# A change to a kernel

A Trainium2 kernel in Tile for eight cores. Each change is traced through the code before it is run; then its result is given, and at the end why.

## The inputs

From the reference program:

~~~python
kernel_name = 'mk_xattn_ffn_d1_seqx_r4_e16a37'
~~~

The reference program's inputs, by name, type and shape, before any split over the cores:

~~~text
x: bfloat16 [128, 128, 256]
ctx_1024: bfloat16 [128, 128, 256]
L0_xattn_wq_w: bfloat16 [256, 256]
L0_xattn_wq_b: bfloat16 [256]
L0_xattn_wk_w: bfloat16 [256, 256]
L0_xattn_wk_b: bfloat16 [256]
L0_xattn_wv_w: bfloat16 [256, 256]
L0_xattn_wv_b: bfloat16 [256]
L0_xattn_wo_w: bfloat16 [256, 256]
L0_xattn_wo_b: bfloat16 [256]
L0_ffn_Wg: bfloat16 [8, 256]
L0_ffn_ln_scale: bfloat16 [8, 256]
L0_ffn_ln_bias: bfloat16 [8, 256]
L0_ffn_W1: bfloat16 [8, 256, 64]
L0_ffn_b1: bfloat16 [8, 64]
L0_ffn_W2: bfloat16 [8, 64, 256]
L0_ffn_b2: bfloat16 [8, 256]
~~~

## The kernel

This version passes the check below.

~~~python
from concourse import mybir
from concourse.bass import MemoryType
from concourse.libnrt import PhysicalAddress, get_dma_mask_from_physical, logical_to_physical_core_id
BF = mybir.dt.bfloat16
F32 = mybir.dt.float32
EN = mybir.EngineType
ALU = mybir.AluOpType
ACTF = mybir.ActivationFunctionType
AX = mybir.AxisListType
C8 = ("core_a", "core_b", "hbm")
EPS = 1e-5
BIG = 1e30
SAFE_LO, SAFE_HI = 1e-30, 1e30
PRE = "L0_xattn_"
FF = "L0_ffn_"
def input_shard_spec():
    return {"x": (C8, None, None), "ctx_1024": (C8, None, None)}
def kernel(tc, ins, outs):
    nc = tc.nc
    out = outs[0]
    x_d, c_d = ins["x"], ins["ctx_1024"]
    V, S, T, G = nc.vector, nc.scalar, nc.tensor, nc.gpsimd
    NG, GB = 8, 2
    GT = GB * 128
    NB = NG * GB
    UN = [(GB * g, GB) for g in range(NG)]
    SN = UN[:-2] + [(n, 1) for n in range(NB - 4, NB)]
    from contextlib import ExitStack
    with ExitStack() as es:
        cp = es.enter_context(tc.sbuf_pool(name="const", bufs=1))
        wp = es.enter_context(tc.sbuf_pool(name="work", bufs=2))
        ps = es.enter_context(tc.tile_pool(name="psS", bufs=1, space=MemoryType.PSUM))
        po_p = es.enter_context(tc.tile_pool(name="psO", bufs=1, space=MemoryType.PSUM))
        pm = es.enter_context(tc.tile_pool(name="psM", bufs=3, space=MemoryType.PSUM))
        def mm_tile(shape, dt=F32):
            return pm.tile(shape, dt, tag="M", name="pm")
        xg = [cp.tile([128, GB, 256], BF, name=f"x{g}") for g in range(NG)]
        cTs = [cp.tile([128, 2, GT], BF, name=f"cT{g}") for g in range(NG)]
        wts = {n: cp.tile([128, 2, 256], BF, name=n + "T") for n in ("wk", "wq", "wv", "wo")}
        def load_x(g, eng):
            eng.dma_start(out=xg[g][:], in_=x_d[GB * g : GB * g + GB].rearrange("b t d -> t b d"))
        def load_c(g):
            nc.sync.dma_start_transpose(out=cTs[g][:], in_=c_d[GB * g : GB * g + GB].rearrange("b t d -> (b t) d"))
        def load_w(n):
            nc.sync.dma_start_transpose(out=wts[n][:], in_=ins[f"{PRE}{n}_w"][:, :])
        w1n = cp.tile([128, 2, 8, 64], BF, name="w1n")
        w2n = cp.tile([128, 4, 256], BF, name="w2n")
        sA = cp.tile([128, 256], BF, name="sA")
        sB = cp.tile([128, 256], BF, name="sB")
        b2p = cp.tile([128, 256], BF, name="b2p")
        bqc = cp.tile([128, 2], BF, name="bqc")
        bvc = cp.tile([128, 2], BF, name="bvc")
        bor = cp.tile([1, 256], BF, name="bor")
        b1r = cp.tile([1, 512], BF, name="b1r")
        load_x(0, nc.sync)
        nc.scalar.dma_start(out=bqc[:], in_=ins[PRE + "wq_b"].rearrange("(k p) -> p k", p=128))
        load_x(1, nc.scalar)
        nc.scalar.dma_start(out=bvc[:], in_=ins[PRE + "wv_b"].rearrange("(k p) -> p k", p=128))
        load_x(2, nc.scalar)
        load_c(0)
        for n in ("wk", "wq", "wv"):
            load_w(n)
        load_w("wo")
        nc.sync.dma_start(out=bor[:], in_=ins[PRE + "wo_b"].rearrange("(o d) -> o d", o=1))
        load_c(1)
        for k in range(2):
            nc.sync.dma_start(out=w1n[:, k], in_=ins[FF + "W1"][:, 128 * k : 128 * k + 128, :].rearrange("e p h -> p e h"))
        ident = cp.tile([128, 128], BF, name="ident")
        G.memset(ident[:], 0.0)
        G.affine_select(out=ident[:], in_=ident[:], pattern=[[-1, 128]], compare_op=ALU.not_equal,
                        fill=1.0, base=0, channel_multiplier=1)
        zz = cp.tile([128, 512], BF, name="zz")
        V.memset(zz[:], 0.0)
        ones = cp.tile([128, 128], BF, name="ones")
        V.memset(ones[:], 1.0)
        warm = cp.tile([1, 2], F32, name="warm")
        G.memset(warm[:], 0.0)
        S.activation(out=warm[:, 1:2], in_=warm[:, 0:1], func=ACTF.Exp)
        V.memset(sA[:], 0.0)
        V.memset(sB[:], 0.0)
        V.memset(b2p[:], 0.0)
        nc.sync.dma_start(out=sA[0:8, :], in_=ins[FF + "ln_bias"][:, :])
        nc.sync.dma_start(out=sB[0:8, :], in_=ins[FF + "ln_scale"][:, :])
        nc.sync.dma_start(out=sB[32:40, :], in_=ins[FF + "Wg"][:, :])
        nc.sync.dma_start(out=b2p[0:8, :], in_=ins[FF + "b2"][:, :])
        nc.sync.dma_start(out=b1r[:], in_=ins[FF + "b1"].rearrange("(o e) h -> o (e h)", o=1))
        for g in range(2, NG):
            load_c(g)
            if g + 1 < NG:
                load_x(g + 1, nc.sync)
            if g == 3:
                nc.sync.dma_start(out=w2n[:], in_=ins[FF + "W2"].rearrange("e h d -> (e h) d").rearrange("(k p) d -> p k d", p=128))
        mhalf = cp.tile([128, GB], F32, name="mhalf")
        G.memset(mhalf[:], -0.5)
        bot = cp.tile([128, 1], F32, name="bot")
        for j in range(4):
            G.memset(bot[32 * j : 32 * j + 32, :], 1.0)
            G.memset(bot[32 * j : 32 * j + 16, :], 0.0)
        desc = cp.tile([128, GB, 8], F32, name="desc")
        G.iota(desc[:], pattern=[[0, GB], [-1, 8]], base=8, channel_multiplier=0,
               allow_small_or_imprecise_dtypes=True)
        onesr = cp.tile([1, 128], BF, name="onesr")
        G.memset(onesr[:], 1.0)
        selr = cp.tile([1, 128], BF, name="selr")
        G.memset(selr[:], 0.0)
        G.memset(selr[:, 0:8], 1.0)
        mskw = cp.tile([128, 512], F32, name="mskw")
        va = [cp.tile([128, GB, 16, 17], BF, name=f"va{i}") for i in range(4)]
        for t in va:
            V.memset(t[:, :, :, 16:17], 1.0)
        ohx = [cp.tile([128, GB, 128], BF, name=f"ohx{i}") for i in range(3)]
        for t in ohx:
            V.memset(t[:], 0.0)
        kT, qT, qo, xTs, xns, xres = {}, {}, {}, {}, {}, {}
        x1, ans, pts, pos, anTs, xhs, mvs, rss, hTs, oTs, obs, hids = {}, {}, {}, {}, {}, {}, {}, {}, {}, {}, {}, {}
        bqf = cp.tile([128, 2], F32, name="bqf")
        rec = cp.tile([128, NB, 16], F32, name="rec")
        bo = cp.tile([128, 256], F32, name="bo")
        lnT = cp.tile([128, 2, 2, 128], BF, name="lnT")
        w1s = cp.tile([128, 2, 8, 64], BF, name="w1s")
        em = cp.tile([128, 512], BF, name="em")
        def copy(eng, **kw):
            (S.copy if eng is S else V.tensor_copy)(**kw)
        def trans(src, dst, eng, nb=GB):
            pt = mm_tile([128, 2, nb * 128], BF)
            for kk in range(2):
                for b in range(nb):
                    T.transpose(pt[:, kk, b * 128 : (b + 1) * 128], src[:, b, kk * 128 : (kk + 1) * 128], ident[:])
            copy(eng, out=dst[:], in_=pt[:])
        bvb = cp.tile([128, 2, 128], BF, name="bvb")
        def prep_o():
            pb = mm_tile([128, 256])
            for k in range(2):
                T.matmul(pb[:], lhsT=bvb[:, k, :], rhs=wts["wo"][:, k, :], start=k == 0, stop=False)
            T.matmul(pb[:], lhsT=onesr[:], rhs=bor[:], start=False, stop=True)
            S.copy(out=bo[:], in_=pb[:])
        def prep_m():
            mv3 = mskw[:].rearrange("p (e h) -> p e h", e=8)
            G.memset(mskw[:], 0.0)
            G.affine_select(out=mv3, in_=mv3, pattern=[[-1, 8], [0, 64]], compare_op=ALU.not_equal,
                            fill=-BIG, base=-8, channel_multiplier=1)
        def prep_f1():
            pt = mm_tile([128, 2, 2, 128], BF)
            for k in range(2):
                T.transpose(pt[:, 0, k, :], sA[:, k * 128 : (k + 1) * 128], ident[:])
                T.transpose(pt[:, 1, k, :], sB[:, k * 128 : (k + 1) * 128], ident[:])
            S.copy(out=lnT[:], in_=pt[:])
            for k in range(2):
                G.tensor_tensor(out=w1s[:, k], in0=w1n[:, k], in1=lnT[:, 1, k, 0:8].unsqueeze(2).to_broadcast([128, 8, 64]), op=ALU.mult)
        def prep_f2():
            pr = mm_tile([128, 512])
            for k in range(2):
                T.matmul(pr[:], lhsT=lnT[:, 0, k, :], rhs=w1n[:, k].rearrange("p e h -> p (e h)"), start=k == 0, stop=False)
            T.matmul(pr[:], lhsT=selr[:], rhs=b1r[:], start=False, stop=True)
            V.tensor_tensor(out=em[:], in0=pr[:], in1=mskw[:], op=ALU.add)
        def stats(key, src, nb):
            st = wp.tile([128, nb, 6], F32, name=f"st{nb}")
            mvs[key] = wp.tile([128, nb, 2], F32, name=f"mv{nb}", bufs=6)
            for b in range(nb):
                V.bn_stats(out=st[:, b, :], in_=src[:, b, :])
            for b in range(nb):
                V.bn_aggr(out=mvs[key][:, b, :], in_=st[:, b, :])
        def rstd(key, double, nb, eng=G):
            rs = rss[key] = wp.tile([128, nb], F32, name=f"rs{nb}", bufs=6)
            s1, s2 = (1.0 + EPS, EPS * EPS) if double else (1.0, EPS)
            eng.tensor_scalar(out=rs[:], in0=mvs[key][:, :, 1], scalar1=s1, scalar2=s2, op0=ALU.mult, op1=ALU.add)
            G.tensor_tensor(out=rs[:], in0=rs[:], in1=mhalf[:, 0:nb], op=ALU.pow)
        def apply(key, src, dst, eng, nb):
            for b in range(nb):
                eng.tensor_scalar(out=dst[:, b, :], in0=src[:, b, :], scalar1=mvs[key][:, b, 0:1], scalar2=rss[key][:, b : b + 1],
                                  op0=ALU.subtract, op1=ALU.mult)
        def A_st(g, eng=G):
            stats(("a", g), xg[g], GB)
            rstd(("a", g), False, GB, eng)
        def A_ap(g, eng):
            xns[g] = wp.tile([128, GB, 256], BF, name="xn", bufs=4)
            apply(("a", g), xg[g], xns[g], eng, GB)
        def A_ln(g, eng):
            A_st(g)
            A_ap(g, eng)
        pks = {}
        def A_k(g, m):
            if m == 0:
                kT[g] = wp.tile([128, 2, GT], BF, name="kT", bufs=3)
                pks[g] = mm_tile([128, 2, GT])
            for k in range(2):
                T.matmul(pks[g][:, m], lhsT=wts["wk"][:, k, m * 128 : (m + 1) * 128], rhs=cTs[g][:, k, :], start=k == 0, stop=k == 1)
            if m == 1:
                S.copy(out=kT[g][:], in_=pks[g][:])
        def A_xt(g, eng):
            xTs[g] = wp.tile([128, 2, GT], BF, name="xT", bufs=3)
            trans(xns[g], xTs[g], eng)
        def A_q(g):
            qT[g] = wp.tile([128, 2, GT], BF, name="qT", bufs=3)
            qo[g] = wp.tile([128, 2, GT], BF, name="qo", bufs=3)
            pq = mm_tile([128, 2, GT])
            for m in range(2):
                for k in range(2):
                    T.matmul(pq[:, m], lhsT=wts["wq"][:, k, m * 128 : (m + 1) * 128], rhs=xTs[g][:, k, :], start=k == 0, stop=k == 1)
            V.tensor_tensor(out=qT[g][:], in0=pq[:], in1=bqf[:].unsqueeze(2).to_broadcast([128, 2, GT]), op=ALU.add)
            V.tensor_scalar(out=qo[g][:], in0=qT[g][:], scalar1=bot[:], scalar2=None, op0=ALU.mult)
        def A_v(g):
            pv = mm_tile([128, 2, 256])
            for b in range(GB):
                for k in range(2):
                    T.matmul(pv[:, b, :], lhsT=cTs[g][:, k, b * 128 : (b + 1) * 128], rhs=wts["wv"][:, k, :], start=k == 0, stop=k == 1)
            S.copy(out=va[g % 4][:, :, :, 0:16], in_=pv[:].rearrange("p b (h d) -> p b h d", h=16))
        def mkres(g):
            xres[g] = wp.tile([128, GB, 256], F32, name="xres", bufs=3)
            G.tensor_tensor(out=xres[g][:], in0=xg[g][:], in1=bo[:].unsqueeze(1).to_broadcast([128, GB, 256]), op=ALU.add)
        def scores(r):
            n, hx = divmod(r, 2)
            g, b = divmod(n, GB)
            bs = slice(b * 128, (b + 1) * 128)
            sp = ps.tile([128, 2, 4, 128], F32, tag=f"S{hx}", name="sp")
            for w in range(4 if r in (29, 30) else 2 if r < 6 else 1):
                T.matmul(sp[:, 0, w], lhsT=zz[:, 0:128], rhs=zz[:, 0:128], start=True, stop=True)
            for m in range(2):
                for p in range(2):
                    for i in range(2):
                        j = 2 * hx + i
                        rw = slice(32 * j, 32 * j + (32 if p else 16))
                        q = qo[g] if p else qT[g]
                        T.matmul(sp[:, i, 2 * m + p, :], lhsT=kT[g][rw, m, bs], rhs=q[rw, m, bs], start=True, stop=True,
                                 tile_position=(32 * j, 0))
            pts[r] = wp.tile([128, 2, 4, 128], BF, name="pt", bufs=3)
            S.activation(out=pts[r][:], in_=sp[:], func=ACTF.Exp, scale=0.25)
        def av(r):
            n, hx = divmod(r, 2)
            g, b = divmod(n, GB)
            if hx == 0:
                pos[n] = po_p.tile([128, 16, 17], F32, tag="O", name="po")
            for si in range(2):
                for mp in range(4):
                    h = (mp // 2) * 8 + 2 * (2 * hx + si) + mp % 2
                    T.matmul(pos[n][:, h, :], lhsT=pts[r][:, si, mp, :], rhs=va[g % 4][:, b, h, :], start=True, stop=True)
            if hx == 1:
                u, i = unit[n]
                if i == 0:
                    ans[u] = wp.tile([128, UN[u][1], 256], BF, name=f"an{UN[u][1]}")
                rb = rec[:, n, :]
                V.reciprocal(out=rb, in_=pos[n][:, :, 16])
                V.tensor_tensor(out=ans[u][:, i, :].rearrange("p (h d) -> p h d", h=16), in0=pos[n][:, :, 0:16],
                                in1=rb.unsqueeze(2).to_broadcast([128, 16, 16]), op=ALU.mult)
        unit = {n0 + i: (u, i) for u, (n0, nb) in enumerate(UN) for i in range(nb)}
        def W_t(u, eng=V):
            nb = UN[u][1]
            anTs[u] = wp.tile([128, 2, nb * 128], BF, name=f"anT{nb}")
            trans(ans[u], anTs[u], eng, nb)
        def W_o(u):
            n0, nb = UN[u]
            x1[u] = wp.tile([128, nb, 256], BF, name=f"x1{nb}", bufs=8 if nb == GB else 2)
            pw = mm_tile([128, nb, 256])
            for b in range(nb):
                for k in range(2):
                    T.matmul(pw[:, b, :], lhsT=anTs[u][:, k, b * 128 : (b + 1) * 128], rhs=wts["wo"][:, k, :], start=k == 0, stop=k == 1)
            i = n0 % GB
            V.tensor_tensor(out=x1[u][:], in0=pw[:], in1=xres[n0 // GB][:, i : i + nb, :], op=ALU.add)
        def W_s(u, eng=G):
            nb = UN[u][1]
            stats(("w", u), x1[u], nb)
            rstd(("w", u), True, nb, eng)
        def W_a(u):
            nb = UN[u][1]
            xhs[u] = wp.tile([128, nb, 256], BF, name=f"xh{nb}")
            apply(("w", u), x1[u], xhs[u], V, nb)
        def W_h(u, eng=V):
            nb = UN[u][1]
            hTs[u] = wp.tile([128, 2, nb * 128], BF, name=f"hT{nb}", bufs=6 if nb == GB else 2)
            trans(xhs[u], hTs[u], eng, nb)
        pls = {}
        def W_r(u, part=None):
            nb = UN[u][1]
            if part == 1:
                return W_pick(u, pls[u])
            pl = pls[u] = mm_tile([128, nb, 8])
            for b in range(nb):
                for k in range(2):
                    T.matmul(pl[:, b, :], lhsT=hTs[u][:, k, b * 128 : (b + 1) * 128], rhs=lnT[:, 1, k, 32:40], start=k == 0, stop=k == 1)
            if part is None:
                W_pick(u, pl)
        def W_pick(u, pl):
            nb = UN[u][1]
            mx = wp.tile([128, nb], F32, name=f"mx{nb}")
            eq = wp.tile([128, nb, 8], F32, name=f"eq{nb}")
            V.tensor_reduce(out=mx[:], in_=pl[:], axis=AX.X, op=ALU.max)
            V.tensor_tensor(out=eq[:], in0=pl[:], in1=mx[:].unsqueeze(2).to_broadcast([128, nb, 8]), op=ALU.is_ge)
            V.tensor_tensor(out=eq[:], in0=eq[:], in1=desc[:, 0:nb, :], op=ALU.mult)
            V.tensor_reduce(out=mx[:], in_=eq[:], axis=AX.X, op=ALU.max)
            ox = ohx[u % 3]
            for o, op in ((0, ALU.is_equal), (8, ALU.not_equal)):
                V.tensor_tensor(out=ox[:, 0:nb, o : o + 8], in0=eq[:], in1=mx[:].unsqueeze(2).to_broadcast([128, nb, 8]), op=op)
        def W_x(u, eng=V):
            nb = UN[u][1]
            po = mm_tile([128, nb * 128], BF)
            for b in range(nb):
                T.transpose(po[:, b * 128 : (b + 1) * 128], ohx[u % 3][:, b], ident[:])
            oTs[u] = wp.tile([128, nb * 128], BF, name=f"oT{nb}", bufs=6 if nb == GB else 2)
            copy(eng, out=oTs[u][:], in_=po[:])
        nf = [0]
        phs = {}
        def F1(u, part=None, mts=range(4)):
            nt = UN[u][1] * 128
            ts = slice(0, nt) if part is None else slice(part * 128, part * 128 + 128)
            if mts[0] == 0:
                if part in (None, 0):
                    hids[u] = wp.tile([128, 4, nt], BF, name=f"hid{nt}", bufs=3)
                phs[u] = ps.tile([128, 4, ts.stop - ts.start], F32, tag=f"S{nf[0] % 2}", name="ph")
                nf[0] += 1
            for mt in mts:
                T.matmul(phs[u][:, mt, :], lhsT=em[:, mt * 128 : (mt + 1) * 128], rhs=oTs[u][:, ts], start=True, stop=False)
                for k in range(2):
                    T.matmul(phs[u][:, mt, :], lhsT=w1s[:, k].rearrange("p e h -> p (e h)")[:, mt * 128 : (mt + 1) * 128],
                             rhs=hTs[u][:, k, ts], start=False, stop=k == 1)
            if mts[-1] == 3:
                S.activation(out=hids[u][:, :, ts], in_=phs[u][:], func=ACTF.Gelu)
        pfs = {}
        onpe = set()
        def F2(u, b, ship=None, pe=False):
            n = UN[u][0] + b
            k = next(k for k, (n0, nb) in enumerate(SN) if n0 <= n < n0 + nb)
            n0, nb = SN[k]
            i = n - n0
            if i == 0:
                pfs[k] = mm_tile([128, nb, 256])
            bs = slice(b * 128, (b + 1) * 128)
            T.matmul(pfs[k][:, i, :], lhsT=oTs[u][:, bs], rhs=b2p[:], start=True, stop=False)
            for kt in range(4):
                T.matmul(pfs[k][:, i, :], lhsT=hids[u][:, kt, bs], rhs=w2n[:, kt, :], start=False, stop=kt == 3 and not pe)
            if pe:
                onpe.add(k)
                T.matmul(pfs[k][:, i, :], lhsT=ident[:], rhs=x1[u][:, b, :], start=False, stop=True)
            if i == nb - 1:
                if ship is hold:
                    return
                finish(k, ship)
        def hold(k):
            pass
        def finish(k, ship=None):
            n0, nb = SN[k]
            u = unit[n0][0]
            obs[k] = wp.tile([128, nb, 256], BF, name=f"ob{nb}", bufs=8 if nb == GB else 4)
            o = n0 - UN[u][0]
            if k in onpe:
                S.copy(out=obs[k][:], in_=pfs[k][:])
                onpe.discard(k)
            else:
                V.tensor_tensor(out=obs[k][:], in0=pfs[k][:], in1=x1[u][:, o : o + nb, :], op=ALU.add)
            (ship or send)(k)
        big = cp.tile([128, 7, NB, 256], BF, name="big")
        again = nc.dram_tensor("again", [128, 7, NB, 256], BF)
        flag = cp.tile([128, 1], F32, name="flag")
        flags = cp.tile([128, 8, 1], F32, name="flags")
        low = cp.tile([128, 1], F32, name="low")
        lowi = cp.tile([128, 1], mybir.dt.int32, name="lowi")
        whole = cp.tile([128, NB, 256], BF, name="whole")
        es.enter_context(nc.named_scope("main"))
        ccs = []
        def open_exchange():
            ccs.append(es.enter_context(tc.collective(replica_groups=[list(range(8))], shared_outs=[big[:], again[:], flags[:]],
                                                      sems=len(SN) + 2 + LATE)))
        LATE = len(SN)
        ok = cp.tile([128, NB * 16], F32, name="ok")
        okb = cp.tile([128, NB * 16], BF, name="okb")
        def check():
            r2 = rec[:].rearrange("p n h -> p (n h)")
            G.tensor_scalar(out=ok[:], in0=r2, scalar1=SAFE_LO, scalar2=None, op0=ALU.is_ge)
            G.tensor_scalar(out=okb[:], in0=r2, scalar1=SAFE_HI, scalar2=None, op0=ALU.is_le)
            G.tensor_tensor(out=okb[:], in0=okb[:], in1=ok[:], op=ALU.mult)
        def check_send():
            pc = mm_tile([128, NB * 16])
            T.matmul(pc[:], lhsT=ones[:], rhs=okb[:], start=True, stop=True)
            V.tensor_reduce(out=flag[:], in_=pc[:], axis=AX.X, op=ALU.min)
            ccs[0].remote_dma_broadcast_einops(flags[:], flag[:], remote_sem=ccs[0].sems[len(SN)], repeat="R p f -> S p R f")
            ccs[0].wait_inc(ccs[0].sems[len(SN)], 16, acquire=[flags[:]])
        def check_end():
            V.tensor_reduce(out=low[:], in_=flags[:].rearrange("p r f -> p (r f)"), axis=AX.X, op=ALU.min)
            V.tensor_copy(out=lowi[:], in_=low[:])
        def safe_scores(r):
            n, hx = divmod(r, 2)
            g, b = divmod(n, GB)
            bs = slice(b * 128, (b + 1) * 128)
            sp = ps.tile([128, 2, 4, 128], F32, tag=f"S{hx}", name="sp")
            for m in range(2):
                for p in range(2):
                    for i in range(2):
                        j = 2 * hx + i
                        rw = slice(32 * j, 32 * j + (32 if p else 16))
                        q = qo[g] if p else qT[g]
                        T.matmul(sp[:, i, 2 * m + p, :], lhsT=q[rw, m, bs], rhs=kT[g][rw, m, bs], start=True, stop=True,
                                 tile_position=(32 * j, 0))
            top = wp.tile([128, 8], F32, name="top")
            dif = wp.tile([128, 8, 128], F32, name="dif", bufs=1)
            pn = wp.tile([128, 8, 128], BF, name="pn", bufs=1)
            s8 = sp[:].rearrange("p i c s -> p (i c) s")
            V.tensor_reduce(out=top[:], in_=s8, axis=AX.X, op=ALU.max)
            V.tensor_tensor(out=dif[:], in0=s8, in1=top[:].unsqueeze(2).to_broadcast([128, 8, 128]), op=ALU.subtract)
            S.activation(out=pn[:], in_=dif[:], func=ACTF.Exp, scale=0.25)
            pt = mm_tile([128, 8, 128], BF)
            for i in range(8):
                T.transpose(pt[:, i, :], pn[:, i, :], ident[:])
            pts[r] = wp.tile([128, 2, 4, 128], BF, name="pt", bufs=3)
            V.tensor_copy(out=pts[r][:], in_=pt[:].rearrange("p (i c) t -> p i c t", i=2))
        def redo():
            for g in range(NG):
                A_ln(g, V)
                A_k(g, 0)
                A_k(g, 1)
                A_xt(g, V)
                A_q(g)
                A_v(g)
                mkres(g)
                for r in range(4 * g, 4 * g + 4):
                    safe_scores(r)
                    av(r)
                for stage in (W_t, W_o, W_s, W_a, W_h, W_r, W_x, F1):
                    stage(g)
                for b in range(GB):
                    F2(g, b, resend)
        def resend(k):
            n0, nb = SN[k]
            V.tensor_copy(out=whole[:, n0 : n0 + nb, :], in_=obs[k][:])
            if k < len(SN) - 1:
                return
            cc = ccs[0]
            sem = cc.sems[len(SN) + 1]
            for arm in tc.SwitchCoreId([EN.Pool, EN.SP]):
                r = arm.logical % 8
                base = arm.logical - r
                if r == 0:
                    tot = 0
                    for rr in range(1, 8):
                        pp = logical_to_physical_core_id(base + rr, arm.node_id_4, trn_type="TRN2")
                        tot += bin(get_dma_mask_from_physical(pp, arm.pa.phys)).count("1")
                    nc.sync.dma_start(out=out[0:NB].rearrange("b t d -> t b d"), in_=whole[:])
                    cc.wait_inc(sem, tot, acquire=[again[:]])
                    for rr in range(1, 8):
                        nc.sync.dma_start(out=out[NB * rr : NB * rr + NB].rearrange("b t d -> t b d"), in_=again[:, rr - 1])
                else:
                    tp = logical_to_physical_core_id(base, arm.node_id_4, trn_type="TRN2")
                    pa = PhysicalAddress.from_phys(tp, node_id=arm.node_id_4)
                    cc.remote_dma(again[:, r - 1], whole[:], remote_sem=sem, pid=pa.pnc, routing_id=pa.rid,
                                  dma_engine_mask=get_dma_mask_from_physical(arm.pa.phys, tp))
        def send(u):
            cc = ccs[0]
            n0, nb = SN[u]
            gs = slice(n0, n0 + nb)
            for arm in tc.SwitchCoreId([EN.Pool, EN.SP]):
                r = arm.logical % 8
                base = arm.logical - r
                if r == 0:
                    tot = 0
                    for rr in range(1, 8):
                        pp = logical_to_physical_core_id(base + rr, arm.node_id_4, trn_type="TRN2")
                        tot += bin(get_dma_mask_from_physical(pp, arm.pa.phys)).count("1")
                    if u == 0:
                        cc.wait_entry_barrier(synchronizes=[big[:]])
                    nc.sync.dma_start(out=out[gs].rearrange("b t d -> t b d"), in_=obs[u][:])
                    cc.wait_inc(cc.sems[u], tot, acquire=[big[:, :, gs, :]])
                    rest = out[NB:].rearrange("(r b) t d -> t r b d", b=NB)
                    for b in range(n0, n0 + nb):
                        nc.sync.dma_start(out=rest[:, :, b, :], in_=big[:, :, b, :])
                else:
                    tp = logical_to_physical_core_id(base, arm.node_id_4, trn_type="TRN2")
                    pa = PhysicalAddress.from_phys(tp, node_id=arm.node_id_4)
                    mask = get_dma_mask_from_physical(arm.pa.phys, tp)
                    late = u - (len(SN) - LATE)
                    own = [cc.sems[len(SN) + 2 + i] for i in range(LATE)]
                    cc.remote_dma(big[:, r - 1, gs, :], obs[u][:], remote_sem=cc.sems[u], pid=pa.pnc, routing_id=pa.rid,
                                  dma_engine_mask=mask, local_sem=own[late] if late >= 0 else None)
                    if late == LATE - 1:
                        for i in range(LATE):
                            cc.wait_inc(own[i], bin(mask).count("1"), acquire_for_writing=[obs[len(SN) - LATE + i][:]],
                                        block_collective=True)
        def dummy(k):
            dm = mm_tile([128, 512])
            for _ in range(k):
                T.matmul(dm[:], lhsT=zz[:, 0:128], rhs=zz[:], start=True, stop=True)
        NR = 2 * NB
        plan = {r: [] for r in range(NR + 1)}
        post = {r: [] for r in range(NR + 1)}
        def at(r, fn, *args, where=plan, pri=1):
            where[min(max(r, 0), NR)].append((pri, fn, args))
        def do(lst):
            for _, fn, args in sorted(lst, key=lambda e: e[0]):
                fn(*args)
        FPH = {21: (0, 1, 2), 29: (3, 4)}
        for g in range(NG):
            q = 4 * g
            if g == 0:
                at(0, A_v, 0, pri=-2)
            else:
                at(q - 5, A_xt, g, S)
                at(q - 3, A_q, g, pri=-1)
                at(q - 4, A_k, g, 0)
                at(q - 4, A_k, g, 1)
                at(q - 1, A_v, g)
            at(q + 3, mkres, g)
            if g + 2 < NG:
                at(q - 1, A_ln, g + 2, G if g else V, where=post)
            if g == NG - 2:
                at(q + 5, W_t, g, pri=0)
                at(q + 5, W_o, g, where=post)
                at(q + 5, W_s, g, where=post)
                at(q + 6, W_a, g, where=post)
            elif g < NG - 1:
                e = g == NG - 3
                at(q + 5, W_t, g, S, pri=0)
                at(q + 6, W_o, g, where=post)
                at(q + 6, W_s, g, where=post)
                at(q + 8, W_a, g, where=post)
                at(q + (9 if e else 10), W_h, g, pri=0 if e else 2)
                if e:
                    at(q + 9, W_r, g, where=post, pri=2)
                    at(q + 11, W_x, g, pri=1.5)
                else:
                    at(q + 11, W_r, g, pri=2)
                    if g not in (2, 4):
                        at(q + 13, W_x, g, pri=1.5)
        at(12, open_exchange, where=post)
        at(1, prep_o)
        at(3, prep_f1)
        at(5, prep_f2)
        for r0, us in FPH.items():
            for j, u in enumerate(us):
                for b in range(GB):
                    if (u, b) == (4, 1):
                        at(31, F2, u, b, None, True, pri=1)
                    elif (u, b) == (4, 0):
                        at(30, F2, u, b, None, True, pri=3)
                    else:
                        at(r0 if u == 0 else r0 + 2 * j + b - (len(us) > 2), F2, u, b, None, u == 4, pri=3)
        with tc.manual_schedule(engines={EN.PE, EN.Activation, EN.DVE, EN.Pool}):
            dummy(9)
            A_st(0, V)
            A_ap(0, V)
            A_st(1, V)
            A_xt(0, V)
            A_k(0, 0)
            A_k(0, 1)
            V.tensor_copy(out=bqf[:], in_=bqc[:])
            A_q(0)
            A_ap(1, V)
            V.tensor_copy(out=bvb[:], in_=bvc[:].unsqueeze(2).to_broadcast([128, 2, 128]))
            dummy(2)
            prep_m()
            for r in range(NR):
                if r in FPH:
                    nf[0] = 1
                    F1(FPH[r][0])
                    W_x(FPH[r][-1])
                    for u in FPH[r][1:]:
                        F1(u)
                    do([e for e in plan[r] if e[0] < 3])
                    plan[r] = [e for e in plan[r] if e[0] >= 3]
                scores(r)
                do(plan[r])
                if r:
                    av(r - 1)
                do(post[r])
            S.activation(out=warm[:, 1:2], in_=warm[:, 0:1], func=ACTF.Gelu)
            nf[0] = 0
            av(NR - 1)
            check()
            W_h(6)
            F1(5, 0)
            W_t(7)
            W_r(6, 0)
            F1(5, 1, (0, 1))
            W_r(6, 1)
            W_o(7)
            F1(5, 1, (2, 3))
            W_s(7, V)
            F2(5, 0, None, True)
            W_x(6, S)
            check_send()
            F2(5, 1, None, True)
            F1(6, 0)
            F1(6, 1)
            W_a(7)
            W_h(7)
            F2(6, 0, None, True)
            W_r(7)
            F2(6, 1, None, True)
            W_x(7)
            F1(7, 0)
            F1(7, 1)
            F2(7, 0, None, True)
            F2(7, 1)
            check_end()
        safe = nc.values_load(lowi[0:1, 0:1], min_val=0, max_val=128)
        with tc.If(safe != 128):
            redo()
~~~

## The check

Each version is built for the chip and then run in the instruction-level simulator with its race detector on. The run must end, and the outputs must be finite and agree with the reference within bounds. A version can fail by a data race, a semaphore race, a deadlock, NaN or inf, wrong values, a read of memory that it has not written, or a refusal by the build. The simulator fills memory that was never written with NaN and refuses most reads of bytes that still belong to an earlier tile. Tile gives a tile its slot at its first write; tiles of one tag take their slots in the order in which the code first writes them, while other ready work may be reordered; a deadlock over slots is found when the kernel is built.

## Change 1, to the kernel above

~~~diff
--- before.py
+++ after.py
@@ -215,14 +215,12 @@
             sp = ps.tile([128, 2, 4, 128], F32, tag=f"S{hx}", name="sp")
             for w in range(4 if r in (29, 30) else 2 if r < 6 else 1):
                 T.matmul(sp[:, 0, w], lhsT=zz[:, 0:128], rhs=zz[:, 0:128], start=True, stop=True)
-            for m in range(2):
-                for p in range(2):
-                    for i in range(2):
-                        j = 2 * hx + i
-                        rw = slice(32 * j, 32 * j + (32 if p else 16))
-                        q = qo[g] if p else qT[g]
-                        T.matmul(sp[:, i, 2 * m + p, :], lhsT=kT[g][rw, m, bs], rhs=q[rw, m, bs], start=True, stop=True,
-                                 tile_position=(32 * j, 0))
+            for p in range(2):
+                for j in range(4):
+                    rw = slice(32 * j, 32 * j + (32 if p else 16))
+                    q = qo[g] if p else qT[g]
+                    T.matmul(sp[:, j % 2, 2 * (j // 2) + p, :], lhsT=kT[g][rw, hx, bs], rhs=q[rw, hx, bs], start=True, stop=True,
+                             tile_position=(32 * j, 0))
             pts[r] = wp.tile([128, 2, 4, 128], BF, name="pt", bufs=3)
             S.activation(out=pts[r][:], in_=sp[:], func=ACTF.Exp, scale=0.25)
         def av(r):
@@ -232,7 +230,7 @@
                 pos[n] = po_p.tile([128, 16, 17], F32, tag="O", name="po")
             for si in range(2):
                 for mp in range(4):
-                    h = (mp // 2) * 8 + 2 * (2 * hx + si) + mp % 2
+                    h = hx * 8 + 2 * (2 * (mp // 2) + si) + mp % 2
                     T.matmul(pos[n][:, h, :], lhsT=pts[r][:, si, mp, :], rhs=va[g % 4][:, b, h, :], start=True, stop=True)
             if hx == 1:
                 u, i = unit[n]
@@ -381,14 +379,12 @@
             g, b = divmod(n, GB)
             bs = slice(b * 128, (b + 1) * 128)
             sp = ps.tile([128, 2, 4, 128], F32, tag=f"S{hx}", name="sp")
-            for m in range(2):
-                for p in range(2):
-                    for i in range(2):
-                        j = 2 * hx + i
-                        rw = slice(32 * j, 32 * j + (32 if p else 16))
-                        q = qo[g] if p else qT[g]
-                        T.matmul(sp[:, i, 2 * m + p, :], lhsT=q[rw, m, bs], rhs=kT[g][rw, m, bs], start=True, stop=True,
-                                 tile_position=(32 * j, 0))
+            for p in range(2):
+                for j in range(4):
+                    rw = slice(32 * j, 32 * j + (32 if p else 16))
+                    q = qo[g] if p else qT[g]
+                    T.matmul(sp[:, j % 2, 2 * (j // 2) + p, :], lhsT=q[rw, hx, bs], rhs=kT[g][rw, hx, bs], start=True, stop=True,
+                             tile_position=(32 * j, 0))
             top = wp.tile([128, 8], F32, name="top")
             dif = wp.tile([128, 8, 128], F32, name="dif", bufs=1)
             pn = wp.tile([128, 8, 128], BF, name="pn", bufs=1)
~~~

### Trace

1. The hunks, in order.
 - `scores`: the loops `m, p, i` become `p, j`. The half index `m` becomes `hx`, and `j` runs over 0..3 instead of `2 * hx + i`. The output slot becomes `sp[:, j % 2, 2 * (j // 2) + p, :]`. It touches PSUM tags S0 and S1, and reads `kT`, `qT` and `qo`.
 - `av`: the head formula becomes `hx * 8 + 2 * (2 * (mp // 2) + si) + mp % 2`. It touches the index into `pos[n]` and `va`.
 - `safe_scores`: the same loop change with the operands swapped, inside `redo`.
 - No semaphore, pool, tag, shape or buffer count changes.

2. Banks of `sp`. The tile is `[128, 2, 4, 128]` F32. One index of the second dimension covers 4 * 128 * 4 = 2048 bytes, which is exactly one PSUM bank. So `sp[:, 0]` is one bank and `sp[:, 1]` the next. S0 and S1 take two banks each, O takes one (16 * 17 * 4 = 1088 bytes), and M takes three, since its largest tile is 2 KiB. That makes eight of eight, as before. No space question arises.

3. Is every slot written, and once? Take r = 0 (hx = 0, g = 0, b = 0).
 - p = 0: j = 0 writes (0, 0), j = 1 writes (1, 0), j = 2 writes (0, 2), j = 3 writes (1, 2).
 - p = 1: the outputs are (0, 1), (1, 1), (0, 3), (1, 3).
 - All eight 128-column slots are covered once, so the `Exp` over `sp[:]` reads no unwritten word. r = 31 (hx = 1, g = 7, b = 1) covers the same slots on tag S1.

4. Do the heads match? The score in slot (si, mp) was made with m = hx, j = 2 * (mp // 2) + si, p = mp % 2. Rows 32j to 32j + 16 of half m hold head 8m + 2j. The p = 1 product over 32 rows uses `qo`, whose first 16 rows in each group are zeroed through `bot`, so it leaves head 8m + 2j + 1.
 - The expected head is therefore 8 * hx + 2 * (2 * (mp // 2) + si) + mp % 2, which is the new line in `av`.
 - For hx = 0, si = 1, mp = 3: j = 3, p = 1, head 7, and the formula gives 0 + 2 * 3 + 1 = 7.
 - For hx = 1, si = 0, mp = 2: j = 2, head 12, and the formula gives 8 + 4 = 12.
 - hx = 0 yields heads 0..7 and hx = 1 yields heads 8..15, so `pos[n]` is complete before the `reciprocal` under `if hx == 1`. The numbers are right in exact terms.

5. Are the operands legal? `kT[g][rw, hx, bs]` and `q[rw, hx, bs]` start at partition 0, 32, 64 or 96, equal to the row in `tile_position=(32 * j, 0)`. K is 16 or 32, and the output has 128 partitions starting at 0. hx is 0 or 1 in a dimension of two. `kT[g]`, `qT[g]` and `qo[g]` are written whole, both halves, in `A_k` and `A_q` before the first `scores` of that group. Nothing here refuses.

6. Which row tiles write which bank? In the version before, `j = 2 * hx + i` went to `sp[:, i]`. For hx = 0, row tile 0 wrote only bank 0 of the tile and row tile 1 only bank 1. For hx = 1, row tile 2 wrote only bank 0 of S1 and row tile 3 only bank 1 of S1. One bank saw one row tile per score tile.
 Now `j % 2` picks the bank with j over 0..3. Bank 0 receives row tiles 0 and 2, and bank 1 receives row tiles 1 and 3.

7. Can the two matmuls of one bank be in flight together? The issue order for p = 0 is:
 - row tile 0 into bank 0, columns 0..127;
 - row tile 1 into bank 1, columns 0..127;
 - row tile 2 into bank 0, columns 256..383;
 - row tile 3 into bank 1, columns 256..383.
 Each streams 128 columns. The Trainium skill's page on TensorE says that matmuls in distinct row groups run concurrently, with starts about 4 ns apart, while N = 128 takes about 53 ns of streaming even when warm. So row tile 2 starts roughly 8 ns after row tile 0, while row tile 0 is still delivering columns into bank 0. Both cover output partitions 0..127, hence all four quadrants of that bank.

8. Do disjoint columns save it? The PSUM page of the Trainium skill states that different row tiles cannot access the same bank at the same time and that software must synchronise them. It reports such writes to one bank × quadrant raising the collision error at four or more fp32 columns per matmul; this case has 128. Different slots in one bank do not help.

9. Does anything order the pair? Both are TensorE instructions on one queue, with no wait or semaphore between them in the code. In-order start and completion of matmuls does not keep their write windows apart. Two TensorE writes within one tile get queue order only from the scheduler, and `tc.manual_schedule` over EN.PE adds no wait. The only instruction between row tiles 0 and 2 is row tile 1, on a third row group, which delays nothing. No line closes the question.

10. Do the `zz` matmuls close it? `T.matmul(sp[:, 0, w], lhsT=zz[:, 0:128], ...)` uses all 128 rows and precedes the loop. It shares row groups with every later matmul, so it is no row tile of another strip. It also comes before the group, so it separates nothing inside.

11. The p boundary. After row tile 3 at p = 0 comes row tile 0 at p = 1 into bank 0, two matmuls behind row tile 2 in the same bank. The same conflict recurs there, and in every `scores(r)` for r = 0..31.

12. `start=True` flags. Each write clears the bank's bits, but nothing in `sp` accumulates (`stop=True` each time), so a cleared bit costs no partial sum. This concern ends harmlessly.

13. `safe_scores` carries the same bank assignment, with the operands swapped. It sits behind `tc.If(safe != 128)`, so it is met only if the check fails at run time, later than `scores(0)`.

14. Slots and waits. `pts` keeps three slots and is written and read in the same order; `pos[n]` is still allocated at hx = 0. Dependencies of `Exp` on the matmuls cover the whole tile as before. No deadlock or semaphore question appears.

15. Weighing. The head arithmetic, coverage and operands are consistent, so wrong indexing is not expected. The fault is the placement of row tiles 0 and 2 (and 1 and 3) in one PSUM bank with nothing ordering them, met from `scores(0)` on every schedule. The forecast is a PSUM bank conflict reported as a data race.

Verdict before the run: it fails with a data race (chance of passing: 8 in 100).

### Result

The version failed with a data race.

~~~text
concourse.bass_interp.WorkerRaceCondition: Worker process crashed during simulation: 1 (exit code 1), 2 (exit code 1), 3 (exit code 1), 4 (exit code 1), 5 (exit code 1), 6 (exit code 1), 7 (exit code 1), 8 (exit code 1)
Worker 1 raised bass_rust.PsumBankConflict: PSUM bank conflict (core 0): PE WRITE(sp_301) and the earlier PE WRITE(sp_301) both use PSUM bank 0, partitions 0-31, and nothing orders them: the earlier instruction is PE instruction #52 and engine PE is only synchronized with PE instructions through #42. PSUM collision: two Tensor Engine matmuls from different row tiles (stationary operands at SBUF partitions 0 and 64, tiling mode 32x128) write the same PSUM bank quadrant (partitions 0-127 and 0-127) without ordering. The PE array runs different row tiles of one tiling mode concurrently; on trn2 t [cut]
Prior Instruction I-304 :  PE Matmult wait:S[DVE_88]>=27 out=[dt.float32@sp_301_set:[[1024, 128], [1, 128]]] in=[dt.bfloat16@qT_281_set:[[512, 16], [1, 128]], dt.bfloat16@kT_273_set:[[512, 16], [1, 128]]] start_tensor_calc=True stop_tensor_calc=True tile_size=(32, 128) tile_position=(0, 0) ldweights=False  layer=timed_kernel/main
Current Instruction I-306 :  PE Matmult out=[dt.float32@sp_301_set+256:[[1024, 128], [1, 128]]] in=[dt.bfloat16@qT_281_set+32768:[[512, 16], [1, 128]], dt.bfloat16@kT_273_set+32768:[[512, 16], [1, 128]]] start_tensor_calc=True stop_tensor_calc=True tile_size=(32, 128) tile_position=(64, 0) ldweights=False  layer=timed_kernel/main
Prior Instruction Traceback:
File "kernel.py", line 552, in kernel
scores(r)
File "kernel.py", line 222, in scores
T.matmul(sp[:, j % 2, 2 * (j // 2) + p, :], lhsT=kT[g][rw, hx, bs], rhs=q[rw, hx, bs], start=True, stop=True,
~~~

## Trying a fix

Step 6, with 7 to 9, found it: I-304 (PE #52, row tile 0) and I-306 (+256, row tile 64) write bank 0 of sp_301, PE synchronized only through #42; the message is cut after "on trn2 t". Each row tile needs its own bank, in safe_scores too.

~~~diff
--- before.py
+++ after.py
@@ -213,15 +213,16 @@
             g, b = divmod(n, GB)
             bs = slice(b * 128, (b + 1) * 128)
-            sp = ps.tile([128, 2, 4, 128], F32, tag=f"S{hx}", name="sp")
+            sps = [ps.tile([128, 2, 4, 128], F32, tag=f"S{a}", name="sp") for a in range(2)]
             for w in range(4 if r in (29, 30) else 2 if r < 6 else 1):
-                T.matmul(sp[:, 0, w], lhsT=zz[:, 0:128], rhs=zz[:, 0:128], start=True, stop=True)
+                T.matmul(sps[0][:, 0, w], lhsT=zz[:, 0:128], rhs=zz[:, 0:128], start=True, stop=True)
             for p in range(2):
                 for j in range(4):
                     rw = slice(32 * j, 32 * j + (32 if p else 16))
                     q = qo[g] if p else qT[g]
-                    T.matmul(sp[:, j % 2, 2 * (j // 2) + p, :], lhsT=kT[g][rw, hx, bs], rhs=q[rw, hx, bs], start=True, stop=True,
+                    T.matmul(sps[j // 2][:, j % 2, p, :], lhsT=kT[g][rw, hx, bs], rhs=q[rw, hx, bs], start=True, stop=True,
                              tile_position=(32 * j, 0))
             pts[r] = wp.tile([128, 2, 4, 128], BF, name="pt", bufs=3)
-            S.activation(out=pts[r][:], in_=sp[:], func=ACTF.Exp, scale=0.25)
+            for a in range(2):
+                S.activation(out=pts[r][:, :, 2 * a : 2 * a + 2, :], in_=sps[a][:, :, 0:2, :], func=ACTF.Exp, scale=0.25)
         def av(r):
             n, hx = divmod(r, 2)
@@ -379,17 +380,20 @@
             g, b = divmod(n, GB)
             bs = slice(b * 128, (b + 1) * 128)
-            sp = ps.tile([128, 2, 4, 128], F32, tag=f"S{hx}", name="sp")
+            sps = [ps.tile([128, 2, 4, 128], F32, tag=f"S{a}", name="sp") for a in range(2)]
             for p in range(2):
                 for j in range(4):
                     rw = slice(32 * j, 32 * j + (32 if p else 16))
                     q = qo[g] if p else qT[g]
-                    T.matmul(sp[:, j % 2, 2 * (j // 2) + p, :], lhsT=q[rw, hx, bs], rhs=kT[g][rw, hx, bs], start=True, stop=True,
+                    T.matmul(sps[j // 2][:, j % 2, p, :], lhsT=q[rw, hx, bs], rhs=kT[g][rw, hx, bs], start=True, stop=True,
                              tile_position=(32 * j, 0))
             top = wp.tile([128, 8], F32, name="top")
             dif = wp.tile([128, 8, 128], F32, name="dif", bufs=1)
             pn = wp.tile([128, 8, 128], BF, name="pn", bufs=1)
-            s8 = sp[:].rearrange("p i c s -> p (i c) s")
-            V.tensor_reduce(out=top[:], in_=s8, axis=AX.X, op=ALU.max)
-            V.tensor_tensor(out=dif[:], in0=s8, in1=top[:].unsqueeze(2).to_broadcast([128, 8, 128]), op=ALU.subtract)
+            for a in range(2):
+                for i in range(2):
+                    s2 = sps[a][:, i, 0:2, :]
+                    cs = slice(4 * i + 2 * a, 4 * i + 2 * a + 2)
+                    V.tensor_reduce(out=top[:, cs], in_=s2, axis=AX.X, op=ALU.max)
+                    V.tensor_tensor(out=dif[:, cs, :], in0=s2, in1=top[:, cs].unsqueeze(2).to_broadcast([128, 2, 128]), op=ALU.subtract)
             S.activation(out=pn[:], in_=dif[:], func=ACTF.Exp, scale=0.25)
             pt = mm_tile([128, 8, 128], BF)
~~~

Row tile j now has one of four banks, j % 2 of tag S0 or S1, in every score tile, while pts keeps its layout and av its heads. PSUM stays at eight banks. Both tags are now taken in each scores call, so scores(r) waits for the exponentials of r - 1, which precede it in program order; no waiting cycle follows. The four-dimensional Exp slices and the reordered slot use with F1 are the remaining small risks. Chance of passing: 87 in 100.

The patched version passed the check.

The run confirms that one bank per row tile in each `scores` call ends the conflict and keeps the outputs right; the patched version was not run on a chip. The patch cures the fault and keeps the split of heads by `hx`. It narrows the overlap with the exponentials of the previous call: `scores(r)` as a whole does not wait for both of them, as the try has it. Its first matmuls, into S0, need only the `Exp` that read S0, while the first into S1 needs the second `Exp` too. Scores fill only half of each tile. "Each row tile needs its own bank" is too strong: ordering the writes would also do. The `safe_scores` hunks were not tested alone, and nothing printed shows that `redo` was executed in the passing run.

## Why change 1 failed

The deciding rule is on the Trainium skill's PSUM page: different row tiles may not access one PSUM bank at the same time, and software must keep them apart. Before the change `j = 2 * hx + i` with `sp[:, i, ...]` gave each bank one row tile per score tile.

The fault is real on a chip too: the page measured error 1004 for such writes at four or more fp32 columns per matmul, and these have 128.

The trace in hindsight. Steps 6 to 9 decided it, and they hold. Step 9's claim that `tc.manual_schedule` "adds no wait" rested on builder behaviour not printed; the message settles it for this pair. Step 11's repeat at the p boundary and step 13's copy in `safe_scores` were not run to a report. The head arithmetic of step 4 is borne out by the patched version, which keeps the new line in `av` and the layout of `pts` and passes.

To carry over. When matmuls with `tile_position` at different row offsets are re-indexed, work out which PSUM bank each row tile writes; two row tiles of one tiling mode writing one bank quadrant need ordering even if their columns are disjoint.
